# A change to a kernel

A Trainium2 kernel in raw Bass. Each change is traced through the code before it is run; then its result is given, and at the end why.

## The inputs

From the reference program:

~~~python
kernel_name = 'mk_sandwich_d1_jaxref_r8_2f93e9'
_drawn_inputs = setup_inputs
def setup_inputs(seed: int=0):
    np.random.seed(seed)
    _w = jnp.asarray
    def _L0_attn_setup():
        import math
        import jax, jax.numpy as jnp
        import numpy as np
        N_HEAD = 16
        key = jax.random.key(seed)
        k1, k2, k3, k4 = jax.random.split(key, 4)
        B, T, C, R = (4, 256, 128, 64)
        std = 0.02
        return {'hidden_states': jax.random.normal(k1, (B, T, C), dtype=jnp.float32), 'W_basis': jax.random.normal(k2, (R, C), dtype=jnp.float32) * std, 'W_v': jax.random.normal(k3, (C, C), dtype=jnp.float32) * std, 'b_v': jnp.zeros((C,), dtype=jnp.float32), 'W_o': jax.random.normal(k4, (C, C), dtype=jnp.float32) * std, 'b_o': jnp.zeros((C,), dtype=jnp.float32)}
    _L0_attn_in = _L0_attn_setup()
    def _L0_ffn_setup():
        import jax, jax.numpy as jnp
        import numpy as np
        D_IN, D_HID = (128, 512)
        def _ternary(key, shape):
            return jax.random.randint(key, shape, -1, 2).astype(jnp.float32)
        def _tlin(x, w, s):
            return jnp.einsum('bsi,oi->bso', x, w) * s
        key = jax.random.key(seed)
        ks = jax.random.split(key, 12)
        inv = lambda fan: 1.0 / np.sqrt(fan).astype(np.float32)
        return {'x': jax.random.normal(ks[0], (4, 256, D_IN), dtype=jnp.float32), 'w1_w': _ternary(ks[1], (D_HID, D_IN)), 'w1_s': jax.random.uniform(ks[2], (D_HID,), dtype=jnp.float32) * inv(D_IN), 'w2_w': _ternary(ks[3], (D_HID, D_IN)), 'w2_s': jax.random.uniform(ks[4], (D_HID,), dtype=jnp.float32) * inv(D_IN), 'h1_w': _ternary(ks[5], (D_HID, D_HID)), 'h1_s': jax.random.uniform(ks[6], (D_HID,), dtype=jnp.float32) * inv(D_HID), 'h2_w': _ternary(ks[7], (D_HID, D_HID)), 'h2_s': jax.random.uniform(ks[8], (D_HID,), dtype=jnp.float32) * inv(D_HID), 'w3_w': _ternary(ks[9], (D_IN, D_HID)), 'w3_s': jax.random.uniform(ks[10], (D_IN,), dtype=jnp.float32) * inv(D_HID)}
    _L0_ffn_in = _L0_ffn_setup()
    _d = {'L0_attn_hidden_states': _L0_attn_in['hidden_states'], 'L0_attn_W_basis': _L0_attn_in['W_basis'], 'L0_attn_W_v': _L0_attn_in['W_v'], 'L0_attn_b_v': _L0_attn_in['b_v'], 'L0_attn_W_o': _L0_attn_in['W_o'], 'L0_attn_b_o': _L0_attn_in['b_o'], 'L0_ffn_w1_w': _L0_ffn_in['w1_w'], 'L0_ffn_w1_s': _L0_ffn_in['w1_s'], 'L0_ffn_w2_w': _L0_ffn_in['w2_w'], 'L0_ffn_w2_s': _L0_ffn_in['w2_s'], 'L0_ffn_h1_w': _L0_ffn_in['h1_w'], 'L0_ffn_h1_s': _L0_ffn_in['h1_s'], 'L0_ffn_h2_w': _L0_ffn_in['h2_w'], 'L0_ffn_h2_s': _L0_ffn_in['h2_s'], 'L0_ffn_w3_w': _L0_ffn_in['w3_w'], 'L0_ffn_w3_s': _L0_ffn_in['w3_s']}
    _x0 = _d['L0_attn_hidden_states']
    _d['L0_attn_hidden_states'] = jax.random.normal(jax.random.fold_in(jax.random.key(seed), 1), (8, 1024, 128), dtype=_x0.dtype)
    del _x0
    return _d
def setup_inputs(seed=0):
    import zlib
    import numpy as np
    out = dict(_drawn_inputs(seed))
    spreads = {'L0_attn_b_v': (0.0, 0.1), 'L0_attn_b_o': (0.0, 0.1)}
    factors = {}
    for name, (base, spread) in spreads.items():
        noise = np.random.default_rng([zlib.crc32(name.encode()), seed]).standard_normal(out[name].shape)
        drawn = base * np.exp(spread * noise) if base else spread * noise
        out[name] = jnp.asarray(drawn.astype(out[name].dtype))
    for name, factor in factors.items():
        out[name] = (out[name] * factor).astype(out[name].dtype)
    return out
~~~

## The kernel

This version passes the check below. Parts that the changes do not touch are left out, as marked.

~~~python
from contextlib import ExitStack
import concourse.bass as bass
from concourse import mybir
F32 = mybir.dt.float32
F32R = mybir.dt.float32r
BF16 = mybir.dt.bfloat16
I32 = mybir.dt.int32
U32 = mybir.dt.uint32
ALU = mybir.AluOpType
ACT = mybir.ActivationFunctionType
AX_X = mybir.AxisListType.X
P = 128
BANK = 512
EPS = 1e-5
NEG = -3.0e38
def layer_kernel(nc, x, w_basis_dup_t, w_v, w_o_t, b_v, b_o, w_mlp_t, s_mlp, s_down, out):
    T = x.shape[1]
    B = x.shape[0]
    C = x.shape[2]
    R = w_basis_dup_t.shape[1] // 2
    HID = w_mlp_t.shape[1]
    KC = HID // P
    NT = T // P
    HALVES = T // BANK
    G = B * T // BANK
    GT = BANK // P
    SCALE = float(R) ** -0.5
    assert C == P and 2 * R == P and HALVES == 2 and B % 2 == 0
    half_tiles = [range(NT // 2), range(NT // 2, NT)]
    chunks = [(j, q, min(BANK, T - q)) for j in range(NT) for q in range(j * P, T, BANK)]
    NCH = len(chunks)
# ... lines 32 to 36 left out
    NMX = len(max_chunks)
    W1, W2, WH1, WH2, W3 = 0, 1, 2, 2 + KC, 2 + 2 * KC
    WK = W3 + 1
    W_STEP = 3
    w_late = range(W_STEP * (B // 2 - 1), WK)
    assert w_mlp_t.shape[0] == WK * P and KC * C == HID
    with ExitStack() as ctx:
        def sb(name, shape, dt=F32, scope=ctx):
            return scope.enter_context(nc.sbuf_tensor(name, shape, dt))
        def sem(name):
            return ctx.enter_context(nc.semaphore(name))
        x_sb = sb("x_sb", [P, B * NT, C])
# ... lines 49 to 52 left out
        ident = sb("ident", [P, P])
# ... lines 54 to 96 left out
        with ExitStack() as two:
# ... lines 98 to 107 left out
            yt = sb("yt", [P, BANK], F32, two)
            y_ln = sb("y_ln", [P, GT, C], F32, two)
        with ExitStack() as one:
            ps = lambda name, shape: one.enter_context(nc.psum_tensor(name, shape, F32))
            ps_prep = ps("ps_prep", [P, 2, BANK])
            ps_max = ps("ps_max", [P, 2, BANK])
            ps_s = ps("ps_s", [P, 2, BANK])
            ps_o = ps("ps_o", [P, 2, BANK])
        with ExitStack() as two:
            ps = lambda name, shape: two.enter_context(nc.psum_tensor(name, shape, F32))
            ps_t = ps("ps_t", [P, GT, P])
            ps_y = ps("ps_y", [P, GT, P])
            ps_g = ps("ps_g", [P, 2, BANK])
            ps_u = ps("ps_u", [P, 2, BANK])
            ps_h = ps("ps_h", [P, 2, BANK])
        consts_ready = sem("consts_ready")
        w_attn_loaded = sem("w_attn_loaded")
        w_mlp_loaded = sem("w_mlp_loaded")
        s_loaded = sem("s_loaded")
        x_loaded = sem("x_loaded")
        out_stored = sem("out_stored")
        setup_pe = sem("setup_pe")
        setup_dve = sem("setup_dve")
        pool_step = sem("pool_step")
        w_hi_ready = sem("w_hi_ready")
        w_lo_ready = sem("w_lo_ready")
        flag_step = sem("flag_step")
        ln1_step = sem("ln1_step")
        ln1_var = sem("ln1_var")
        ln1_rstd = sem("ln1_rstd")
        ln1_ready = sem("ln1_ready")
        xn_ready = sem("xn_ready")
# ... lines 140 to 160 left out
        o_ln_ready = sem("o_ln_ready")
        x1_ready = sem("x1_ready")
        both_step = sem("both_step")
        both_var = sem("both_var")
# ... lines 165 to 173 left out
        h1_hi_ready = sem("h1_hi_ready")
        h1_ready = sem("h1_ready")
        h2_done = sem("h2_done")
        h2_act = sem("h2_act")
        h2_hi_ready = sem("h2_hi_ready")
        h2_ready = sem("h2_ready")
        h3_done = sem("h3_done")
        h3_act = sem("h3_act")
        h3_hi_ready = sem("h3_hi_ready")
        h3_ready = sem("h3_ready")
        y_done = sem("y_done")
        yt_ready = sem("yt_ready")
        y_back = sem("y_back")
        y_ln_ready = sem("y_ln_ready")
        out_ready = sem("out_ready")
        class Steps:
            def __init__(self, eng, semaphore, base):
                self.eng, self.sem, self.value = eng, semaphore, base
            def then(self, ins):
                ins.then_inc(self.sem, 1)
                self.value = self.value + 1
                self.eng.wait_ge(self.sem, self.value)
        def aggregate(v, steps, stats, mean, var, d, eps):
            n = C // 2
            v.tensor_tensor(mean, stats[:, :, 1], stats[:, :, 4], ALU.add)
            steps.then(v.tensor_tensor(d, stats[:, :, 1], stats[:, :, 4], ALU.subtract))
            v.tensor_scalar(mean, mean, 0.5, None, ALU.mult)
            v.scalar_tensor_tensor(out=var, in0=stats[:, :, 2], scalar=2 * n * eps,
                                   in1=stats[:, :, 5], op0=ALU.add, op1=ALU.add)
            steps.then(v.scalar_tensor_tensor(out=d, in0=d, scalar=0.25, in1=d, op0=ALU.mult, op1=ALU.mult))
            return v.scalar_tensor_tensor(out=var, in0=var, scalar=0.5 / n, in1=d,
                                          op0=ALU.mult, op1=ALU.add)
        AGGREGATE_STEPS = 2
        x_cols, y_cols = slice(0, GT), slice(GT, 2 * GT)
        LN1_STEPS = 2 + AGGREGATE_STEPS
        POST_STEPS = 1 + AGGREGATE_STEPS + 1
        BOTH_STEPS = 1 + AGGREGATE_STEPS
        block = ctx.enter_context(nc.Block())
        @block.sync
        def _(sp):
            xr = x.rearrange("b (t p) c -> b p t c", p=P)
            def load_x(b, b_dram):
                sp.dma_start(x_sb[:, bass.ts(b, NT), :], xr[b_dram]).then_inc(x_loaded, 16)
            load_x(0, 0)
            for dst, src in ((w_basis[:], w_basis_dup_t), (w_v_sb[:], w_v), (w_o_sb[:], w_o_t),
                             (b_v_col[:], b_v), (b_o_bc[:], b_o.to_broadcast([P, C]))):
                sp.dma_start(dst, src).then_inc(w_attn_loaded, 16)
            for b in range(1, B):
                sp.wait_ge(x_loaded, 16 * b)
                load_x(b, b)
                if b == 2:
                    sp.dma_start(w_raw[:], w_mlp_t.rearrange("(k p) n -> p k n", p=P)).then_inc(w_mlp_loaded, 16)
            sp.dma_start(scales[:], s_mlp).then_inc(s_loaded, 16)
            sp.dma_start(s_down_col[:], s_down).then_inc(s_loaded, 16)
            outr = out.rearrange("b (h t p) c -> (b h) p t c", p=P, t=GT)
            with sp.Fori(0, G) as g:
                sp.wait_ge(out_ready, g + 1)
                sp.dma_start(outr[bass.ds(g, 1)].rearrange("g p t c -> (g p) t c"),
                             x_sb[:, bass.ts(g, GT), :]).then_inc(out_stored, 16)
            sp.wait_ge(out_stored, 16 * G)
        @block.gpsimd
        def _(pool):
            st = Steps(pool, pool_step, 0)
            st.then(pool.memset(ident[:], 0.0))
            st.then(pool.affine_select(out=ident[:], in_=ident[:], compare_op=ALU.not_equal, fill=1.0,
                                       base=0, pattern=[[-1, P]], channel_multiplier=1))
            st.then(pool.tensor_copy(ident_bf[:], ident[:]))
            st.then(pool.memset(mask_q[:], 0.0))
            st.then(pool.affine_select(out=mask_q[:], in_=mask_q[:], compare_op=ALU.is_ge, fill=NEG,
                                       base=0, pattern=[[-1, P]], channel_multiplier=1))
            st.then(pool.memset(mask_k[:], 0.0))
            st.then(pool.affine_select(out=mask_k[:], in_=mask_k[:], compare_op=ALU.is_ge, fill=NEG,
# ... lines 246 to 251 left out
            def copy_hm(b, p):
                for h in range(HALVES):
                    s = slice(h * BANK, (h + 1) * BANK)
                    pool.wait_ge(hi_ready, HALVES * b + h + 1)
                    pool.tensor_tensor(lat_hm[p][0:R, s], lat_hh[p][0:R, s].bitcast(F32),
                                       ones[0:R, 0:1].to_broadcast([R, BANK]),
                                       ALU.mult).then_inc(hm_ready, 1)
            def rstd1(b):
                pool.wait_ge(ln1_var, b + 1)
                pool.tensor_tensor(ln_rstd[:], ln_var[:], minus_half[:], ALU.pow).then_inc(ln1_rstd, 1)
            def rstd_post(b):
                pool.wait_ge(post_var, b + 1)
                pool.tensor_tensor(post_rstd[:], post_v[:], minus_half[:], ALU.pow).then_inc(post_ready, 1)
            def add_x1(b):
                pool.wait_ge(o_ln_ready, b + 1)
                xs = x_sb[:, bass.ts(b, NT), :]
                pool.tensor_tensor(xs, xs, o_ln[:], ALU.add).then_inc(x1_ready, 1)
            def rstd_both(n, cols=slice(None)):
                pool.wait_ge(both_var, n + 1)
                pool.tensor_tensor(ln_rstd[:, cols], ln_var[:, cols], minus_half[:, cols],
                                   ALU.pow).then_inc(both_ready, 1)
            def lo_weights(k):
                pool.wait_ge(w_hi_ready, k + 1)
                w = bass.ds(k, 1)
                pool.tensor_tensor(w_lo[:, w], w_raw[:, w], w_hi[:, w].bitcast(F32),
                                   ALU.subtract).then_inc(w_lo_ready, 1)
# ... lines 278 to 281 left out
            def step(b, p, weights=(), first=False, last=False):
                if not first:
                    rstd_post(b - 1)
                copy_hm(b + 1, 1 - p)
                for k in weights:
                    lo_weights(k)
                if last:
                    rstd_both(0)
                else:
                    rstd1(b + 2)
                if not first:
                    add_x1(b - 1)
            step(0, 0, [0, 1], first=True)
            step(1, 1, [2])
            with pool.Fori(1, B // 2 - 1) as i:
                step(2 * i, 0, [W_STEP * i, W_STEP * i + 1])
                step(2 * i + 1, 1, [W_STEP * i + 2])
            step(B - 2, 0, w_late, last=True)
            rstd_post(B - 2)
            add_x1(B - 2)
            def add_y(g):
                pool.wait_ge(y_ln_ready, g + 1)
                xs = x_sb[:, bass.ts(g, GT), :]
                pool.tensor_tensor(xs, xs, y_ln[:], ALU.add).then_inc(out_ready, 1)
            rstd_both(1, x_cols)
            rstd_post(B - 1)
            rstd_both(2, x_cols)
            add_x1(B - 1)
            with pool.Fori(2, G - 2) as g:
                rstd_both(g + 1)
                add_y(g - 2)
            for g in range(G - 2, G + 2):
                rstd_both(g + 1, y_cols)
                add_y(g - 2)
        @block.scalar
        def _(act):
            def normalise(b, h, halves=1):
                if h == 0:
                    act.wait_ge(ln1_ready, b + 1)
                for t in half_tiles[h]:
                    ins = act.activation(xn[:, t, :], x_sb[:, bass.ds(b * NT + t, 1), :],
                                         ACT.Identity, bias=ln_bias[:, t:t + 1], scale=ln_rstd[:, t:t + 1])
                ins.then_inc(xn_ready, halves)
            def copy_xt(b):
                for h in range(HALVES):
                    act.wait_ge(t_done, HALVES * b + h + 1)
                    act.copy(xt[:, h * BANK:(h + 1) * BANK], ps_prep[:, h, :]).then_inc(xt_ready, 1)
            def round_lat(b, p, h):
                act.wait_ge(lat_done, HALVES * b + h + 1)
                act.copy(lat_hh[p][:, h * BANK:(h + 1) * BANK], ps_prep[:, h, :]).then_inc(hi_ready, 1)
            def exp(b, j):
                for n, (jj, q, width) in enumerate(chunks):
                    if jj == j:
                        act.wait_ge(scores_done, NCH * b + n + 1)
                        at = probs_at[j] + q - j * P
                        act.activation(probs[:, at:at + width], ps_s[:, n % 2, 0:width], ACT.Exp,
                                       scale=SCALE).then_inc(probs_ready, 1)
            def copy_o(b, p, t):
                act.wait_ge(o_done, NT * b + t + 1)
                act.copy(o_sb[p][:, t, :], ps_o[:, t % 2, 0:C + 1]).then_inc(o_ready, 1)
            def copy_max_row(b, p, bank):
                for h in range(HALVES):
                    act.wait_ge(max_row_done, HALVES * b + h + 1)
                    act.mul(lat_hm[p][R:R + 1, h * BANK:(h + 1) * BANK], bank[R:R + 1, h, :],
                            -1.0).then_inc(max_row_ready, 1)
            def hi_weights(k):
                act.wait_ge(w_mlp_loaded, 16)
                w = bass.ds(k, 1)
                act.copy(w_hi[:, w], w_raw[:, w]).then_inc(w_hi_ready, 1)
            def round_xt(g):
                act.wait_ge(t2_done, g + 1)
                act.copy(xt_hi[:, 0, :], ps_t[:].rearrange("p t c -> p (t c)")).then_inc(xt2_hi_ready, 1)
            def step(b, p, first=False, reuse=True, prep=True, norm=True, weights=()):
                if prep and not first:
                    copy_xt(b + 1)
# ... lines 357 to 406 left out
            def silu(g, c):
                act.wait_ge(g_done, KC * g + c + 1)
                act.activation(gate[:, c % 2, :], ps_g[:, c % 2, :], ACT.Silu,
                               scale=scales[:, 0, c:c + 1]).then_inc(gate_ready, 1)
            def hi_h1(g, c):
                act.wait_ge(gated, KC * g + c + 1)
                act.copy(h1_hi[:, c, :], h1_full[:, c, :]).then_inc(h1_hi_ready, 1)
            def gelu2(g, c):
                act.wait_ge(h2_done, KC * g + c + 1)
                if c >= 2:
                    act.wait_ge(h2_ready, KC * g + c - 1)
                act.activation(h2_full[:, c % 2, :], ps_h[:, c % 2, :], ACT.Gelu,
                               scale=scales[:, 2, c:c + 1]).then_inc(h2_act, 1)
            def hi_h2(g, c):
                act.wait_ge(h2_act, KC * g + c + 1)
                act.copy(h2_hi[:, c, :], h2_full[:, c % 2, :]).then_inc(h2_hi_ready, 1)
            def gelu3(g, c):
                act.wait_ge(h3_done, KC * g + c + 1)
                if c >= 2:
                    act.wait_ge(h3_ready, KC * g + c - 1)
                act.activation(h3_full[:, c % 2, :], ps_h[:, c % 2, :], ACT.Gelu,
                               scale=scales[:, 3, c:c + 1]).then_inc(h3_act, 1)
            def hi_h3(g, c):
                act.wait_ge(h3_act, KC * g + c + 1)
                act.copy(h3_hi[:, c, :], h3_full[:, c % 2, :]).then_inc(h3_hi_ready, 1)
            def scale_y(g):
                act.wait_ge(y_done, g + 1)
                act.activation(yt[:], ps_y[:].rearrange("p t n -> p (t n)"), ACT.Copy,
                               scale=s_down_col[:, 0:1]).then_inc(yt_ready, 1)
            def mlp_step(g, has_t=True, has_3=True, has_y=True, last_o=False):
                silu(g, 0)
                silu(g, 1)
                if last_o:
                    copy_o(B - 1, 1, NT - 3)
                if has_3:
                    hi_h2(g - 1, KC - 1)
                if has_y:
                    scale_y(g - 2)
                hi_h1(g, 0)
                silu(g, 2)
                hi_h1(g, 1)
                silu(g, 3)
                hi_h1(g, 2)
                if last_o:
                    copy_o(B - 1, 1, NT - 2)
                if has_3:
                    gelu3(g - 1, 0)
                hi_h1(g, 3)
                if last_o:
                    copy_o(B - 1, 1, NT - 1)
                if has_3:
                    gelu3(g - 1, 1)
                    hi_h3(g - 1, 0)
                if has_t:
                    round_xt(g + 1)
                if has_3:
                    hi_h3(g - 1, 1)
                    for c in range(2, KC):
                        gelu3(g - 1, c)
                        hi_h3(g - 1, c)
                for c in range(KC):
# ... lines 468 to 470 left out
            act.wait_ge(s_loaded, 32)
            mlp_step(0, has_3=False, has_y=False, last_o=True)
            mlp_step(1, has_y=False)
            with act.Fori(2, G - 1) as g:
                mlp_step(g)
            mlp_step(G - 1, has_t=False)
            hi_h2(G - 1, KC - 1)
            scale_y(G - 2)
            for c in range(KC):
                gelu3(G - 1, c)
                hi_h3(G - 1, c)
            scale_y(G - 1)
        @block.vector
        def _(v):
            def setup():
                v.wait_ge(w_attn_loaded, 80)
                v.tensor_copy(b_v_bc[:], b_v_col[:].to_broadcast([P, P])).then_inc(setup_dve, 1)
                v.wait_ge(setup_pe, 1)
                v.tensor_copy(w_vo[:], ps_prep[:, 0, 0:P]).then_inc(setup_dve, 1)
                v.wait_ge(setup_pe, 2)
                v.tensor_tensor(b_vo_bc[:], ps_prep[:, 1, 0:P], b_o_bc[:], ALU.add).then_inc(setup_dve, 1)
            def ln1_stats(b, half):
                if half == 0:
                    v.wait_ge(x_loaded, 16 * (b + 1))
                for t in half_tiles[half]:
                    ins = v.bn_stats(bn[:, t, :], x_sb[:, bass.ds(b * NT + t, 1), :])
                ins.then_inc(ln1_step, 1)
            def ln1_variance(b):
                v.wait_ge(ln1_step, LN1_STEPS * b + 2)
                aggregate(v, Steps(v, ln1_step, LN1_STEPS * b + 2), bn[:], ln_mean[:], ln_var[:],
                          ln_t[:], EPS).then_inc(ln1_var, 1)
            def ln1_scale(b):
                v.wait_ge(ln1_rstd, b + 1)
                v.scalar_tensor_tensor(out=ln_bias[:], in0=ln_mean[:], scalar=-1.0, in1=ln_rstd[:],
                                       op0=ALU.mult, op1=ALU.mult).then_inc(ln1_ready, 1)
            def lo_lat(b, p):
                for h in range(HALVES):
                    s = slice(h * BANK, (h + 1) * BANK)
                    v.wait_ge(hi_ready, HALVES * b + h + 1)
                    v.tensor_copy(lat_hl[p][0:R, s], lat_hh[p][0:R, s])
                    v.tensor_tensor(lat_hl[p][R:P, s], ps_prep[R:P, h, :],
                                    lat_hh[p][R:P, s].bitcast(F32), ALU.subtract)
                    v.tensor_tensor(lat_l1[p][0:R, s], ps_prep[0:R, h, :],
                                    lat_hh[p][0:R, s].bitcast(F32), ALU.subtract).then_inc(lo_ready, 1)
            def bias_values(b, p, h):
                v.wait_ge(val_done, HALVES * b + h + 1)
                n = BANK // P
                v.tensor_tensor(values[p][:, h * n:(h + 1) * n, 0:C],
                                ps_prep[:, h, :].rearrange("p (t c) -> p t c", c=C),
                                b_vo_bc[:].unsqueeze(1).to_broadcast([P, n, C]),
                                ALU.add).then_inc(val_ready, 1)
            def take_max(b, n):
                t, k, width = max_chunks[n]
                v.wait_ge(max_scores_done, NMX * b + n + 1)
                v.reduce_max(row_max[:, k // BANK, t:t + 1], ps_max[:, n % 2, 0:width],
                             AX_X).then_inc(max_ready, 1)
            def join_max(b):
                v.wait_ge(max_ready, NMX * (b + 1))
                two = slice(BANK // P, NT)
                v.tensor_tensor(row_max[:, 0, two], row_max[:, 0, two], row_max[:, 1, two],
                                ALU.max).then_inc(max_joined, 1)
            def post_stats(b, p, tiles):
                for t in tiles:
                    v.wait_ge(o_ready, NT * b + t + 1)
                    ins = v.bn_stats(post_bn[:, t, :], o_sb[p][:, t, 0:C])
                return ins
            def post_variance(b, p, ins):
                st = Steps(v, post_step, POST_STEPS * b)
                st.then(ins)
                r = o_sb[p][:, :, C]
                v.scalar_tensor_tensor(out=post_r2[:], in0=r, scalar=EPS, in1=r,
                                       op0=ALU.mult, op1=ALU.mult)
                st.then(aggregate(v, st, post_bn[:], post_mean[:], post_v[:], post_t[:], 0.0))
                v.tensor_tensor(post_v[:], post_v[:], post_r2[:], ALU.add).then_inc(post_var, 1)
            def post_normalise(b, p, tiles):
                for t in tiles:
                    ins = v.tensor_scalar(o_ln[:, t, :], o_sb[p][:, t, 0:C], post_mean[:, t:t + 1],
                                          post_rstd[:, t:t + 1], ALU.subtract, ALU.mult)
                if tiles[-1] == NT - 1:
                    ins.then_inc(o_ln_ready, 1)
            def prep_step(b, p, first=False, last=False):
# ... lines 552 to 584 left out
                post_stats(b, p, range(5, NT - 2))
            def x1_stats(g, first):
                for t in range(GT):
                    ins = v.bn_stats(bn[:, first + t, :], x_sb[:, bass.ds(g * GT + t, 1), :])
                return ins
            def both_variance(n, ins, cols=slice(None)):
                st = Steps(v, both_step, BOTH_STEPS * n)
                st.then(ins)
                aggregate(v, st, bn[:, cols], ln_mean[:, cols], ln_var[:, cols], ln_t[:, cols],
                          EPS).then_inc(both_var, 1)
            def normalise_x1(g, first=0):
                for t in range(GT):
                    a = first + t
                    ins = v.tensor_scalar(xn2[:, t, :], x_sb[:, bass.ds(g * GT + t, 1), :],
                                          ln_mean[:, a:a + 1], ln_rstd[:, a:a + 1],
                                          ALU.subtract, ALU.mult)
                ins.then_inc(xn2_ready, 1)
            def lo_xt(g):
                v.wait_ge(xt2_hi_ready, g + 1)
                v.tensor_tensor(xt_lo[:, 0, :], ps_t[:].rearrange("p t c -> p (t c)"),
                                xt_hi[:, 0, :].bitcast(F32), ALU.subtract).then_inc(xt2_ready, 1)
            def gate_h1(g, c):
                v.wait_ge(gate_ready, KC * g + c + 1)
                v.wait_ge(u_done, KC * g + c + 1)
                v.scalar_tensor_tensor(out=h1_full[:, c, :], in0=ps_u[:, c % 2, :],
                                       scalar=scales[:, 1, c:c + 1], in1=gate[:, c % 2, :],
                                       op0=ALU.mult, op1=ALU.mult).then_inc(gated, 1)
            def lo_h1(g, c):
                v.wait_ge(h1_hi_ready, KC * g + c + 1)
                v.tensor_tensor(h1_lo[:, c, :], h1_full[:, c, :], h1_hi[:, c, :].bitcast(F32),
                                ALU.subtract).then_inc(h1_ready, 1)
            def lo_h2(g, c):
                v.wait_ge(h2_hi_ready, KC * g + c + 1)
                v.tensor_tensor(h2_lo[:, c, :], h2_full[:, c % 2, :], h2_hi[:, c, :].bitcast(F32),
                                ALU.subtract).then_inc(h2_ready, 1)
            def lo_h3(g, c):
                v.wait_ge(h3_hi_ready, KC * g + c + 1)
                v.tensor_tensor(h3_lo[:, c, :], h3_full[:, c % 2, :], h3_hi[:, c, :].bitcast(F32),
                                ALU.subtract).then_inc(h3_ready, 1)
            def y_stats(g):
                v.wait_ge(y_back, g + 1)
                for t in range(GT):
                    ins = v.bn_stats(bn[:, GT + t, :], ps_y[:, t, :])
                return ins
            def normalise_y(g, first=False):
                if not first:
                    v.wait_ge(out_ready, g)
                for t in range(GT):
                    a = GT + t
                    ins = v.tensor_scalar(y_ln[:, t, :], ps_y[:, t, :], ln_mean[:, a:a + 1],
                                          ln_rstd[:, a:a + 1], ALU.subtract, ALU.mult)
                ins.then_inc(y_ln_ready, 1)
            def mlp_step(g, has_x=True, has_t=True, has_3=True, has_y=True, first_y=False,
                         wait_x1=False, post=()):
                gate_h1(g, 0)
                gate_h1(g, 1)
                if has_3:
                    lo_h2(g - 1, KC - 1)
                lo_h1(g, 0)
                gate_h1(g, 2)
                lo_h1(g, 1)
                gate_h1(g, 3)
                if has_3 and has_x:
                    if wait_x1:
                        v.wait_ge(x1_ready, B)
                    ins = x1_stats(g + 2, 0)
                lo_h1(g, 2)
                if has_y:
                    ins = y_stats(g - 2)
                if not has_3:
                    lo_h1(g, 3)
                    ins = x1_stats(g + 2, 0)
                cols = slice(None) if has_x and has_y else x_cols if has_x else y_cols
                both_variance(g + 1, ins, cols)
                if has_3:
                    lo_h1(g, 3)
                    lo_h3(g - 1, 0)
                if has_t:
                    lo_xt(g + 1)
                if has_3:
                    lo_h3(g - 1, 1)
                v.wait_ge(both_ready, g + 2)
                if has_y:
                    normalise_y(g - 2, first_y)
                if has_3:
                    lo_h3(g - 1, 2)
                if has_x:
                    normalise_x1(g + 2)
                if has_3:
                    lo_h3(g - 1, 3)
                for c in range(KC - 1):
                    lo_h2(g, c)
                    if c < len(post):
                        post[c]()
            ln1_stats(0, 0)
            ln1_stats(0, 1)
            ln1_variance(0)
            setup()
            ln1_scale(0)
            for t in half_tiles[1]:
                ins = v.tensor_scalar(xn[:, t, :], x_sb[:, t, :], ln_mean[:, t:t + 1],
                                      ln_rstd[:, t:t + 1], ALU.subtract, ALU.mult)
            ins.then_inc(xn_dve_ready, 1)
            v.wait_ge(xn_ready, HALVES)
            ln1_stats(1, 0)
            ln1_stats(1, 1)
            ln1_variance(1)
            lo_lat(0, 0)
# ... lines 693 to 700 left out
            join_max(0)
            prep_step(0, 0, first=True)
            prep_step(1, 1)
            with v.Fori(1, B // 2 - 1) as i:
                for p in range(2):
                    prep_step(2 * i + p, p)
            prep_step(B - 2, 0, last=True)
            post_variance(B - 2, 0, post_stats(B - 2, 0, range(NT - 2, NT)))
            v.wait_ge(both_ready, 1)
# ... lines 710 to 716 left out
            lo_xt(0)
            normalise_x1(1, GT)
            v.wait_ge(post_ready, B - 1)
            post_normalise(B - 2, 0, range(NT))
            v.wait_ge(s_loaded, 32)
            last = B - 1
            mlp_step(0, has_3=False, has_y=False,
                     post=[lambda: post_stats(last, 1, half_tiles[0]),
                           lambda: post_variance(last, 1, post_stats(last, 1, half_tiles[1]))])
            v.wait_ge(post_ready, B)
            mlp_step(1, has_y=False, post=[lambda: post_normalise(last, 1, half_tiles[0]),
                                           lambda: post_normalise(last, 1, half_tiles[1])])
            mlp_step(2, first_y=True, wait_x1=True)
            with v.Fori(3, G - 2) as g:
                mlp_step(g)
            mlp_step(G - 2, has_x=False)
            mlp_step(G - 1, has_x=False, has_t=False)
            lo_h2(G - 1, KC - 1)
            both_variance(G + 1, y_stats(G - 2), y_cols)
            lo_h3(G - 1, 0)
            lo_h3(G - 1, 1)
            v.wait_ge(both_ready, G + 2)
            normalise_y(G - 2)
            lo_h3(G - 1, 2)
            lo_h3(G - 1, 3)
            both_variance(G + 2, y_stats(G - 1), y_cols)
            v.wait_ge(both_ready, G + 3)
            normalise_y(G - 1)
        @block.tensor
        def _(pe):
            pe.wait_ge(consts_ready, 1)
            pe.wait_ge(w_attn_loaded, 80)
            pe.matmul(ps_prep[:, 0, 0:P], w_v_sb[:], w_o_sb[:], start=True, stop=True).then_inc(setup_pe, 1)
            pe.wait_ge(setup_dve, 1)
            pe.matmul(ps_prep[:, 1, 0:P], b_v_bc[:], w_o_sb[:], start=True, stop=True).then_inc(setup_pe, 1)
            pe.wait_ge(setup_dve, 3)
            def transpose_x(b, h):
                pe.wait_ge(xn_ready, HALVES * b + h + 1)
                for t in half_tiles[h]:
                    c = t * P - h * BANK
                    ins = pe.transpose(ps_prep[:, h, c:c + P], xn[:, t, :], ident[:])
                ins.then_inc(t_done, 1)
            def latents(b, h):
                pe.wait_ge(xt_ready, HALVES * b + h + 1)
                pe.matmul(ps_prep[:, h, :], w_basis[:], xt[:, h * BANK:(h + 1) * BANK],
                          start=True, stop=True).then_inc(lat_done, 1)
            def make_values(b, h):
                pe.wait_ge(lo_ready, HALVES * b + h + 1)
                for t in half_tiles[h]:
                    c = t * P - h * BANK
                    ins = pe.matmul(ps_prep[:, h, c:c + P], xt[:, t * P:(t + 1) * P], w_vo[:],
                                    start=True, stop=True)
                ins.then_inc(val_done, 1)
            def max_scores(b, p, n):
                t, k, width = max_chunks[n]
                if n == 0:
                    pe.wait_ge(hi_ready, HALVES * (b + 1))
                    pe.wait_ge(lo_ready, HALVES * b + 1)
                if n == 1:
                    pe.wait_ge(lo_ready, HALVES * (b + 1))
                if n >= 2:
                    pe.wait_ge(max_ready, NMX * b + n - 1)
                end = (t + 1) * P
                own = k + width == end
                ins = pe.matmul(ps_max[:, n % 2, 0:width], lat_hh[p][:, t * P:end],
                                lat_hl[p][:, k:k + width], start=True, stop=not own)
                if own:
                    ins = pe.matmul(ps_max[:, n % 2, width - P:width], ident_bf[:], mask_q[:],
                                    start=False, stop=True)
                ins.then_inc(max_scores_done, 1)
            def lay_max(b, bank):
                pe.wait_ge(max_joined, b + 1)
                pe.wait_ge(val_ready, HALVES * (b + 1))
                for t in range(NT):
                    h, c = divmod(t * P, BANK)
                    ins = pe.matmul(bank[R:R + 1, h, c:c + P], row_max[:, 0, t:t + 1], ident[:],
                                    start=True, stop=True)
                    if c + P == BANK:
                        ins.then_inc(max_row_done, 1)
            def scores(b, p, j):
                if j == 0:
                    pe.wait_ge(max_row_ready, HALVES * (b + 1))
                    pe.wait_ge(hm_ready, HALVES * (b + 1))
                for n, (jj, q, width) in enumerate(chunks):
                    if jj != j:
                        continue
                    if n >= 2:
                        pe.wait_ge(probs_ready, NCH * b + n - 1)
                    own = q == j * P
                    k = slice(j * P, (j + 1) * P)
                    pe.matmul(ps_s[:, n % 2, 0:width], lat_hh[p][:, k], lat_hl[p][:, q:q + width],
                              start=True, stop=False)
                    ins = pe.matmul(ps_s[:, n % 2, 0:width], lat_l1[p][:, k], lat_hm[p][:, q:q + width],
                                    start=False, stop=not own)
                    if own:
                        ins = pe.matmul(ps_s[:, n % 2, 0:P], ident_bf[:], mask_k[:], start=False, stop=True)
                    ins.then_inc(scores_done, 1)
            def attend(b, p, t):
                pe.wait_ge(probs_ready, NCH * b + chunks_to[t])
                if t >= 2:
                    pe.wait_ge(o_ready, NT * b + t - 1)
                for j in range(t + 1):
                    at = probs_at[j] + (t - j) * P
                    ins = pe.matmul(ps_o[:, t % 2, 0:C + 1], probs[:, at:at + P], values[p][:, j, :],
                                    start=(j == 0), stop=(j == t))
                ins.then_inc(o_done, 1)
            def prep_step(b, p, first=False):
                def maxima(*ns):
                    for n in ns:
                        max_scores(b + 1, 1 - p, n)
                if not first:
                    pe.wait_ge(max_row_ready, HALVES * (b + 1))
                    transpose_x(b + 1, 0)
                    transpose_x(b + 1, 1)
# ... lines 831 to 833 left out
                scores(b, p, 1)
                if not first:
                    latents(b + 1, 1)
                scores(b, p, 2)
# ... lines 838 to 849 left out
                maxima(6)
                scores(b, p, 5)
                maxima(7)
                scores(b, p, 6)
                maxima(8)
                attend(b, p, 5)
                maxima(9, 10)
                attend(b, p, 6)
                maxima(11)
                scores(b, p, 7)
                lay_max(b + 1, ps_prep)
                attend(b, p, 7)
            transpose_x(0, 0)
            pe.wait_ge(xn_dve_ready, 1)
            transpose_x(0, 1)
            latents(0, 0)
            latents(0, 1)
            for n in range(NMX):
                max_scores(0, 0, n)
                if n == 3:
                    make_values(0, 0)
                if n == 4:
                    make_values(0, 1)
                if 6 <= n < 8:
                    pe.wait_ge(val_ready, n - 5)
                    transpose_x(1, n - 6)
                if 8 <= n < 10:
                    latents(1, n - 8)
            lay_max(0, ps_o)
            prep_step(0, 0, first=True)
            prep_step(1, 1)
            with pe.Fori(1, B // 2 - 1) as i:
                for p in range(2):
                    prep_step(2 * i + p, p)
            prep_step(B - 2, 0)
            def transpose_x1(g):
                pe.wait_ge(xn2_ready, g + 1)
                for t in range(GT):
                    ins = pe.transpose(ps_t[:, t, :], xn2[:, t, :], ident[:])
                ins.then_inc(t2_done, 1)
            last = B - 1
            scores(last, 1, 0)
            scores(last, 1, 1)
            for t in range(NT - 3):
# ... lines 894 to 897 left out
                if t == NT - 4:
                    pe.wait_ge(flag_step, 1)
                    pe.matmul(ps_prep[0:1, 1, 0:1], lo_max[:], ones[:, 0:1], start=True,
                              stop=True).then_inc(flag_step, 1)
            scores(last, 1, NT - 1)
            pe.wait_ge(flag_step, 3)
            any_lo = pe.value_load(lo_flag[0:1, 0:1], min_val=0, max_val=1)
            def product(bank, weights, hi, lo, general, ready=None, before=0):
                for k, (chunk, cols) in enumerate(weights):
                    if ready is not None:
                        pe.wait_ge(ready, before + k + 1)
                    passes = [(w_hi, hi), (w_hi, lo)] + ([(w_lo, hi)] if general else [])
                    for n, (w, h) in enumerate(passes):
                        ins = pe.matmul(bank, w[:, chunk, cols], h[:, k, :], start=(k == 0 and n == 0),
                                        stop=(k == len(weights) - 1 and n == len(passes) - 1))
                return ins
            def columns(c):
                return slice(c * P, (c + 1) * P)
            def up(g, c, general):
                if c == 0:
                    pe.wait_ge(xt2_ready, g + 1)
                if c >= 2:
                    pe.wait_ge(gated, KC * g + c - 1)
                product(ps_g[:, c % 2, :], [(W1, columns(c))], xt_hi, xt_lo, general).then_inc(g_done, 1)
                product(ps_u[:, c % 2, :], [(W2, columns(c))], xt_hi, xt_lo, general).then_inc(u_done, 1)
            def hidden2(g, general, first=False):
                pe.wait_ge(h1_ready, KC * (g + 1))
                for c in range(KC):
                    if first and c < 2:
                        pe.wait_ge(o_ready, NT * B - 1 + c)
                    if c >= 2:
                        pe.wait_ge(h2_act, KC * g + c - 1)
                    elif not first:
                        pe.wait_ge(h3_act, KC * g + c - 1)
                    product(ps_h[:, c % 2, :], [(WH1 + k, columns(c)) for k in range(KC)], h1_hi, h1_lo,
                            general).then_inc(h2_done, 1)
            def hidden3(g, c, general):
                if c == 0:
                    pe.wait_ge(h2_ready, KC * (g + 1))
                if c >= 2:
                    pe.wait_ge(h3_act, KC * g + c - 1)
                product(ps_h[:, c % 2, :], [(WH2 + k, columns(c)) for k in range(KC)], h2_hi, h2_lo,
                        general).then_inc(h3_done, 1)
            def down(g, general, first=False):
                if not first:
                    pe.wait_ge(y_ln_ready, g)
                product(ps_y[:].rearrange("p t n -> p (t n)"), [(W3, columns(k)) for k in range(KC)],
                        h3_hi, h3_lo, general, h3_ready, KC * g).then_inc(y_done, 1)
            def transpose_y(g):
                pe.wait_ge(yt_ready, g + 1)
                for t in range(GT):
                    ins = pe.transpose(ps_y[:, t, :], yt[:, t * P:(t + 1) * P], ident[:])
                ins.then_inc(y_back, 1)
            def mlp_step(g, general, has_t=True, has_3=True, has_y=True, first=False):
                if first:
                    pe.wait_ge(probs_ready, NCH * B)
                up(g, 0, general)
                up(g, 1, general)
                if first:
                    attend(last, 1, NT - 3)
                if has_t:
                    transpose_x1(g + 1)
                up(g, 2, general)
                up(g, 3, general)
                if first:
                    attend(last, 1, NT - 2)
                    attend(last, 1, NT - 1)
                if has_y:
                    transpose_y(g - 2)
                if has_3:
                    for c in range(KC):
                        hidden3(g - 1, c, general)
                hidden2(g, general, first)
                if has_3:
                    down(g - 1, general, not has_y)
            def mlp(general):
                mlp_step(0, general, has_3=False, has_y=False, first=True)
                mlp_step(1, general, has_y=False)
                with pe.Fori(2, G - 1) as g:
                    mlp_step(g, general)
                mlp_step(G - 1, general, has_t=False)
                for c in range(KC):
                    hidden3(G - 1, c, general)
                    if c == 0:
                        transpose_y(G - 2)
                down(G - 1, general)
                transpose_y(G - 1)
# ... lines 985 to 988 left out
def kernel(**inputs):
# ... lines 990 to 993 left out
    def a(name):
        return np.asarray(inputs[name])
# ... lines 996 to 1011 left out
    for name, value in in_map.items():
        value = np.ascontiguousarray(value)
        arrays[name + "_dram"] = value
        args.append(nc.dram_tensor(name + "_dram", value.shape, mb.dt.from_np(value.dtype),
                                   kind="ExternalInput").ap())
    x = in_map["x"]
    args.append(nc.dram_tensor("out_dram", x.shape, mb.dt.from_np(x.dtype), kind="ExternalOutput").ap())
# ... lines 1019 to 1022 left out
~~~

## The check

Each version is built for the chip and then run in the instruction-level simulator with its race detector on. The run must end, and the outputs must be finite and agree with the reference within bounds. A version can fail by a data race, a semaphore race, a deadlock, NaN or inf, wrong values, a read of memory that it has not written, or a refusal by the build. The simulator fills memory that was never written with NaN and refuses most reads of bytes that still belong to an earlier tile.

## Change 1, to the kernel above

~~~diff
--- before.py
+++ after.py
@@ -124,6 +124,7 @@
         w_attn_loaded = sem("w_attn_loaded")
         w_mlp_loaded = sem("w_mlp_loaded")
         s_loaded = sem("s_loaded")
+        x0_loaded = [sem(f"x0_loaded{h}") for h in range(HALVES)]
         x_loaded = sem("x_loaded")
         out_stored = sem("out_stored")
         setup_pe = sem("setup_pe")
@@ -186,6 +187,7 @@
         y_back = sem("y_back")
         y_ln_ready = sem("y_ln_ready")
         out_ready = sem("out_ready")
+        last_out_ready = sem("last_out_ready")
         class Steps:
             def __init__(self, eng, semaphore, base):
                 self.eng, self.sem, self.value = eng, semaphore, base
@@ -212,24 +214,29 @@
         @block.sync
         def _(sp):
             xr = x.rearrange("b (t p) c -> b p t c", p=P)
-            def load_x(b, b_dram):
-                sp.dma_start(x_sb[:, bass.ts(b, NT), :], xr[b_dram]).then_inc(x_loaded, 16)
-            load_x(0, 0)
+            for h in range(HALVES):
+                s = half_tiles[h]
+                sp.dma_start(x_sb[:, s.start:s.stop, :], xr[0, :, s.start:s.stop]).then_inc(x0_loaded[h], 16)
             for dst, src in ((w_basis[:], w_basis_dup_t), (w_v_sb[:], w_v), (w_o_sb[:], w_o_t),
                              (b_v_col[:], b_v), (b_o_bc[:], b_o.to_broadcast([P, C]))):
                 sp.dma_start(dst, src).then_inc(w_attn_loaded, 16)
             for b in range(1, B):
-                sp.wait_ge(x_loaded, 16 * b)
-                load_x(b, b)
+                if b > 1:
+                    sp.wait_ge(x_loaded, 16 * (b - 1))
+                sp.dma_start(x_sb[:, bass.ts(b, NT), :], xr[b]).then_inc(x_loaded, 16)
                 if b == 2:
                     sp.dma_start(w_raw[:], w_mlp_t.rearrange("(k p) n -> p k n", p=P)).then_inc(w_mlp_loaded, 16)
             sp.dma_start(scales[:], s_mlp).then_inc(s_loaded, 16)
             sp.dma_start(s_down_col[:], s_down).then_inc(s_loaded, 16)
             outr = out.rearrange("b (h t p) c -> (b h) p t c", p=P, t=GT)
-            with sp.Fori(0, G) as g:
-                sp.wait_ge(out_ready, g + 1)
+            def store(g):
                 sp.dma_start(outr[bass.ds(g, 1)].rearrange("g p t c -> (g p) t c"),
                              x_sb[:, bass.ts(g, GT), :]).then_inc(out_stored, 16)
+            with sp.Fori(0, G - 1) as g:
+                sp.wait_ge(out_ready, g + 1)
+                store(g)
+            sp.wait_ge(last_out_ready, 1)
+            store(G - 1)
             sp.wait_ge(out_stored, 16 * G)
         @block.gpsimd
         def _(pool):
@@ -310,9 +317,10 @@
             with pool.Fori(2, G - 2) as g:
                 rstd_both(g + 1)
                 add_y(g - 2)
-            for g in range(G - 2, G + 2):
+            for g in range(G - 2, G + 1):
                 rstd_both(g + 1, y_cols)
                 add_y(g - 2)
+            rstd_both(G + 2, y_cols)
         @block.scalar
         def _(act):
             def normalise(b, h, halves=1):
@@ -446,11 +454,11 @@
                 silu(g, 2)
                 hi_h1(g, 1)
                 silu(g, 3)
+                if has_3:
+                    gelu3(g - 1, 0)
                 hi_h1(g, 2)
                 if last_o:
                     copy_o(B - 1, 1, NT - 2)
-                if has_3:
-                    gelu3(g - 1, 0)
                 hi_h1(g, 3)
                 if last_o:
                     copy_o(B - 1, 1, NT - 1)
@@ -489,9 +497,11 @@
                 v.tensor_copy(w_vo[:], ps_prep[:, 0, 0:P]).then_inc(setup_dve, 1)
                 v.wait_ge(setup_pe, 2)
                 v.tensor_tensor(b_vo_bc[:], ps_prep[:, 1, 0:P], b_o_bc[:], ALU.add).then_inc(setup_dve, 1)
-            def ln1_stats(b, half):
-                if half == 0:
-                    v.wait_ge(x_loaded, 16 * (b + 1))
+            def ln1_stats(b, half, first=False):
+                if first:
+                    v.wait_ge(x0_loaded[half], 16)
+                elif half == 0:
+                    v.wait_ge(x_loaded, 16 * b)
                 for t in half_tiles[half]:
                     ins = v.bn_stats(bn[:, t, :], x_sb[:, bass.ds(b * NT + t, 1), :])
                 ins.then_inc(ln1_step, 1)
@@ -644,25 +654,24 @@
                 gate_h1(g, 2)
                 lo_h1(g, 1)
                 gate_h1(g, 3)
-                if has_3 and has_x:
-                    if wait_x1:
-                        v.wait_ge(x1_ready, B)
+                if not has_3:
+                    lo_h1(g, 2)
+                    lo_h1(g, 3)
+                if wait_x1:
+                    v.wait_ge(x1_ready, B)
+                if has_x:
                     ins = x1_stats(g + 2, 0)
-                lo_h1(g, 2)
                 if has_y:
                     ins = y_stats(g - 2)
-                if not has_3:
-                    lo_h1(g, 3)
-                    ins = x1_stats(g + 2, 0)
                 cols = slice(None) if has_x and has_y else x_cols if has_x else y_cols
                 both_variance(g + 1, ins, cols)
                 if has_3:
+                    lo_h3(g - 1, 0)
+                    lo_h1(g, 2)
                     lo_h1(g, 3)
-                    lo_h3(g - 1, 0)
+                    lo_h3(g - 1, 1)
                 if has_t:
                     lo_xt(g + 1)
-                if has_3:
-                    lo_h3(g - 1, 1)
                 v.wait_ge(both_ready, g + 2)
                 if has_y:
                     normalise_y(g - 2, first_y)
@@ -676,8 +685,8 @@
                     lo_h2(g, c)
                     if c < len(post):
                         post[c]()
-            ln1_stats(0, 0)
-            ln1_stats(0, 1)
+            ln1_stats(0, 0, first=True)
+            ln1_stats(0, 1, first=True)
             ln1_variance(0)
             setup()
             ln1_scale(0)
@@ -742,6 +751,9 @@
             both_variance(G + 2, y_stats(G - 1), y_cols)
             v.wait_ge(both_ready, G + 3)
             normalise_y(G - 1)
+            v.wait_ge(y_ln_ready, G)
+            xs = x_sb[:, (G - 1) * GT:G * GT, :]
+            v.tensor_tensor(xs, xs, y_ln[:], ALU.add).then_inc(last_out_ready, 1)
         @block.tensor
         def _(pe):
             pe.wait_ge(consts_ready, 1)
@@ -750,6 +762,9 @@
             pe.wait_ge(setup_dve, 1)
             pe.matmul(ps_prep[:, 1, 0:P], b_v_bc[:], w_o_sb[:], start=True, stop=True).then_inc(setup_pe, 1)
             pe.wait_ge(setup_dve, 3)
+            def keep_clock(n):
+                for _ in range(n):
+                    pe.matmul(ps_s[:, 0, 0:P], ident[:], ident[:], start=True, stop=True)
             def transpose_x(b, h):
                 pe.wait_ge(xn_ready, HALVES * b + h + 1)
                 for t in half_tiles[h]:
@@ -859,11 +874,13 @@
                 scores(b, p, 7)
                 lay_max(b + 1, ps_prep)
                 attend(b, p, 7)
+            keep_clock(7)
             transpose_x(0, 0)
             pe.wait_ge(xn_dve_ready, 1)
             transpose_x(0, 1)
             latents(0, 0)
             latents(0, 1)
+            keep_clock(6)
             for n in range(NMX):
                 max_scores(0, 0, n)
                 if n == 3:
@@ -921,7 +938,6 @@
                 product(ps_g[:, c % 2, :], [(W1, columns(c))], xt_hi, xt_lo, general).then_inc(g_done, 1)
                 product(ps_u[:, c % 2, :], [(W2, columns(c))], xt_hi, xt_lo, general).then_inc(u_done, 1)
             def hidden2(g, general, first=False):
-                pe.wait_ge(h1_ready, KC * (g + 1))
                 for c in range(KC):
                     if first and c < 2:
                         pe.wait_ge(o_ready, NT * B - 1 + c)
@@ -930,14 +946,12 @@
                     elif not first:
                         pe.wait_ge(h3_act, KC * g + c - 1)
                     product(ps_h[:, c % 2, :], [(WH1 + k, columns(c)) for k in range(KC)], h1_hi, h1_lo,
-                            general).then_inc(h2_done, 1)
+                            general, h1_ready if c == 0 else None, KC * g).then_inc(h2_done, 1)
             def hidden3(g, c, general):
-                if c == 0:
-                    pe.wait_ge(h2_ready, KC * (g + 1))
                 if c >= 2:
                     pe.wait_ge(h3_act, KC * g + c - 1)
                 product(ps_h[:, c % 2, :], [(WH2 + k, columns(c)) for k in range(KC)], h2_hi, h2_lo,
-                        general).then_inc(h3_done, 1)
+                        general, h2_ready if c == 0 else None, KC * g).then_inc(h3_done, 1)
             def down(g, general, first=False):
                 if not first:
                     pe.wait_ge(y_ln_ready, g)
~~~

### Trace

1. The hunks in diff order:
 - New semaphores `x0_loaded[0..1]` and `last_out_ready`.
 - SP: batch 0 comes in two halves; `x_loaded` now counts batches 1 and up. The last store waits `last_out_ready`.
 - Pool: the final `add_y(G - 1)` is gone; `rstd_both(G + 2)` stays.
 - ACT: `gelu3(g - 1, 0)` moves before `hi_h1(g, 2)`.
 - DVE: `ln1_stats` waits are renumbered. In `mlp_step`, `lo_h1(2)`, `lo_h1(3)`, `lo_h3(0)` and `lo_h3(1)` are reordered. A final add on `x_sb` is appended.
 - PE: `keep_clock` writes `ps_s` bank 0. `hidden2` and `hidden3` replace one full wait by a wait per chunk inside `product` when c == 0.

2. Loads. Can two DMAs share a count? b=1 is issued with no wait; b=2 waits 16; b=3 waits 32. So one `x_loaded` DMA is in flight at a time, and each half of batch 0 has its own semaphore. `ln1_stats(1, 0)` waits `16 * 1`, met only by batch 1. The ranges give slices 0:4 and 4:8 (T=1024, NT=8), and both sides are [P, 4, C]. ACT reads `x_sb` after `ln1_ready`, which follows both statistics halves. Clean.

3. Tail of the outputs. With B=8, G=16. The Pool loop g=2..13 adds groups 0..11; g=14,15,16 adds 12,13,14, with `rstd_both` 15,16,17, then 18. DVE `both_variance(G + 2)` is number 18, and `both_ready` reaches 19 = G+3. `normalise_y(15)` waits `out_ready >= 15`, met by `add_y(14)`, which Pool issues before `rstd_both(18)`. SP loops g=0..14 and needs `out_ready` up to 15. Counts agree.

4. Final DVE add. `y_ln` is complete through `v.wait_ge(y_ln_ready, G)`. The bytes of `x_sb` 60:64 were last written by Pool `add_x1(7)`, and DVE waited `x1_ready` B in `mlp_step(2)`. DVE's own reads lie earlier, before several waits. The operands are all SBUF, fp32, [P, 4, C]. The store follows `last_out_ready`. This holds.

5. `keep_clock`. `ident` is covered by `consts_ready`. The first `ps_s` consumer is `exp`, after `scores` has rewritten the bank on the same engine; matmuls complete in program order by the Trainium skill's TensorE page. No other engine touches `ps_s` at that point.

6. ACT move. Does `gelu3(g - 1, 0)` block something its producer needs? It waits `h3_done` 4(g-1)+1 from `hidden3(g - 1, 0)`. That PE item needs `up(g, 3)` (gated 4g+2), `transpose_y(g - 2)` (scale_y earlier on ACT) and h2_ready up to 4g (`hi_h2(g - 1, 3)` earlier on ACT, `lo_h2(g - 1, 3)` early on DVE). None depends on `hi_h1(g, 2)`. Its target `h3_full` half 0 was last read by `lo_h3(g - 2, 2)`. `down(g - 2)` waits all its `h3_ready`, and `scale_y(g - 2)` waits that `y_done`, before the gelu. At g=1 no earlier gelu3 has written it.

7. DVE order, g=2: `y_stats(0)` waits `y_back` 1, and PE issues `transpose_y(0)` before `hidden3`. `lo_h3(1, 0)` waits `hi_h3(1, 0)`, which on ACT follows `hi_h1(2, 2)`, `hi_h1(2, 3)` and `gelu3(1, 1)`; those need gated 11 and 12 and `h3_done` 6, none needing `lo_h1(2, 2)`, since PE runs `hidden3(1, *)` before `hidden2(2)`. `gelu3(1, 2)` needs h3_ready 5, which `lo_h3(1, 0)` gives. No cycle. At g=0 the new order is lo_h1 2, 3, then statistics, as before. `xt_lo` is still written after `gate_h1(g, 3)`, whose `u_done` covers `up(g, 3)`.

8. `hidden2`. Chunk k waits h1_ready 4g+k+1; `lo_h1` increments in chunk order and follows `hi_h1`. `ps_h` bank 0 is freed by `h3_act` 4g-1 (gelu3(g-1, 2)), bank 1 by 4g. For g=0 the `o_ready` waits stand. Overwriting `h1_hi` in g+1 follows gated, hence `up(g + 1, 0)`, which PE issues after `hidden2(g)`. Sound.

9. `hidden3`. The removed `pe.wait_ge(h2_ready, KC * (g + 1))` did two jobs: data for all chunks, and release of `ps_h` banks 0 and 1. The last occupant of bank 0 is `hidden2(g, 2)`, read by `gelu2(g, 2)`. Now the first matmul of `hidden3(g, 0)` waits only h2_ready 4g+1, which is `lo_h2(g, 0)`. Does another wait order it after `gelu2(g, 2)`?

10. Inside the loop: `hidden3(g - 1, 0)` sits after `up(g, 2)`, which waits gated 4g+1. `gate_h1(g, 0)` waits `silu(g, 0)`, the first ACT item of step g. Lines 468 to 470 of ACT `mlp_step` are left out, but no printed later place runs gelu2, so the step contains it. ACT is strict FIFO by the Trainium skill's PSUM page. So the gelu2 read of step g-1 precedes. Ordered for g-1 = 0..14.

11. The epilogue has no `up`. PE runs `hidden2(15)`, `down(14)`, then `hidden3(15, 0)`. `hidden2(15, 3)` waits h2_act 62, i.e. `gelu2(15, 1)`, not `gelu2(15, 2)` (63). `down(14)` waits `y_ln_ready` 14, from `normalise_y(13)`, and `h3_ready` up to 60, from `lo_h3(14, 3)`. Both DVE items come before `lo_h2(15, 0)`. Then the first `product` matmul waits h2_ready 61.

12. The reader: `gelu2(15, 2)` has `act.wait_ge(h2_ready, KC * g + c - 1)` = 61, plus `h2_done` 63. So increment 61 releases both the ACT read of `ps_h[:, 0, :]` and the PE write with start=True on the same bank and all partitions. Nothing makes the write follow the read. Only the k=1..3 waits follow later, after k=0 has written. `hidden3(15, 1)` onto bank 1 is safe, since k=3 of c=0 has waited 64.

13. In time, the rest of `hidden2` and twelve-odd matmuls of `down(14)` may let the gelu finish first, so values could survive; the accesses remain unordered. The PSUM page asks for semaphore guarding by bank × quadrant.

14. Weighing: the loads, tail, reorderings and warm-up matmuls close. The one fault is in the PE epilogue, where `hidden3(G - 1, 0)` overwrites `ps_h` bank 0 without order against `gelu2(G - 1, 2)`. It is independent of the unseen lines, because the printed wait of gelu2 fixes the relation. The forecast is a data race on PSUM.

Verdict before the run: it fails with a data race (chance of passing: 10 in 100).

### Result

The version failed with a data race.

~~~text
PsumBankConflict: PSUM bank conflict (core 0): Activation READ(ps_h) and the earlier PE WRITE(ps_h) both use PSUM bank 6, partitions 0-31, and nothing orders them: the earlier instruction is PE instruction #2418 and engine Activation is only synchronized with PE instructions through #2400.
Prior Instruction I-4950 :  PE Matmult out=[dt.float32@ps_h_set:[[1024, 128], [1, 512]]] in=[dt.float32r@h2_lo_set:[[2048, 128], [1, 512]], dt.float32r@w_hi_set+3072:[[5632, 128], [1, 128]]] start_tensor_calc=False stop_tensor_calc=False tile_size=(128, 128) tile_position=(0, 0) 
Current Instruction I-1228 : ACT Activation wait:S[h2_ready]>=61 out=[dt.float32@h2_full_set:[[1024, 128], [1, 512]]] in=[dt.float32@ps_h_set:[[1024, 128], [1, 512]], 0, dt.float32@scales_set+10:[[16, 128], [1, 1]], 0] func=ActivationFunctionType.Gelu  update:S[h2_act]++1
~~~

## Trying a fix

Steps 9, 11 and 12 found it. PE #2418 is `hidden3(G - 1, 0)`, pass k=0 with `h2_lo`. The Activation read waiting `h2_ready` 61 is `gelu2(G - 1, 2)`. The repair restores the lost bank release through `h2_act`, keeping the wait per chunk.

~~~diff
--- before.py
+++ after.py
@@ -949,4 +949,6 @@
                             general, h1_ready if c == 0 else None, KC * g).then_inc(h2_done, 1)
             def hidden3(g, c, general):
+                if c == 0:
+                    pe.wait_ge(h2_act, KC * g + KC - 1)
                 if c >= 2:
                     pe.wait_ge(h3_act, KC * g + c - 1)
~~~

For g=15 the wait is `h2_act` 63, given by `gelu2(15, 2)`, so the first write of bank 0 follows that read. The gelu needs only `h2_done` 63 and `h2_ready` 61, neither behind `hidden3`, so no cycle forms. Inside the loop the count is already met by `up(g, 0..3)` order. Bank 1 is covered by chunk k=3 waiting 64. The remaining risk is a second fault that the first stop hid, in the reordered steps or left-out lines. Chance of passing: 88 in 100.

The patched version passed the check.

The run confirms that the race is gone and no other fault shows; it was not run on a chip. The patch cures the fault: in the epilogue chunk 0 can no longer start before `gelu2(G - 1, 2)` ends, an overlap the shared bank forbids, and the later chunk waits stay. Inside the loop the forecast's order rests on left-out ACT lines, likely the place of gelu2. The wait could also stand before the epilogue's `hidden3` loop.

## Why change 1 failed

The deciding rule is on the Trainium skill's PSUM page: two engines that share a bank × quadrant need a semaphore between them. Before the change, `pe.wait_ge(h2_ready, KC * (g + 1))` gave that order too: its full count needed `hi_h2(15, 3)`, which follows every gelu2 of that step in ACT's FIFO. By that page, overlap on a chip raises an error and mostly spoils the read, so harm is possible there (not run).

The trace in hindsight. The forecast before the run was right. Steps 9, 11 and 12 decided it. Step 13 is false for this run in "twelve-odd matmuls of `down(14)`". Twelve is the count with `general` true, when `product` makes three passes. The message's distance from #2400 to #2418 is eight matmuls of `hidden2(15, 3)`, eight of `down(14)` and two more, which fits the two passes made with `general` false. The last chunk of `down(14)` waits for `h3_ready` 60, and DVE then issues `lo_h2(15, 0)`, so little separates the two accesses. The message also calls the PE write the earlier of the two, so the run does not bear out the step's guess that the gelu may finish first. Step 10 rested on left-out ACT lines for the place of gelu2 in the step; neither run settles that, but the epilogue finding does not need it. The patched version keeps the loads, the DVE add at the tail, the reorderings and the warm-up matmuls, and its pass supports, in the simulator, the steps that closed them.

To carry over. When one full semaphore wait becomes per-chunk waits, check what else the full count ordered, especially the release of the PSUM bank that the first matmul overwrites, and trace the epilogue separately, where the loop's other waits are missing.
